# A change to a kernel

A Trainium2 kernel in raw Bass for eight cores. Each change is traced through the code before it is run; then its result is given, and at the end why.

## The inputs

From the reference program:

~~~python
kernel_name = 'mk_recurrent_d1_jaxref_1024_ef04f1'
~~~

The reference program's inputs, by name, type and shape, before any split over the cores:

~~~text
L0_attn_x: float32 [16, 2048, 1024]
L0_attn_norm1_w: float32 [1024]
L0_attn_norm2_w: float32 [1024]
L0_attn_dw_kernel: float32 [1024, 1, 4]
L0_attn_dw_bias: float32 [1024]
L0_attn_pw_w: float32 [1024, 1024]
L0_attn_pw_b: float32 [1024]
L0_attn_x_proj_w: float32 [160, 64]
L0_attn_dt_proj_w: float32 [64, 64]
L0_attn_dt_proj_b: float32 [64]
L0_attn_A_log: float32 [16, 48]
L0_attn_out_proj_w: float32 [1024, 1024]
L0_attn_out_proj_b: float32 [1024]
L0_attn_gate_w: float32 [2048, 1024]
L0_attn_up_w: float32 [2048, 1024]
L0_attn_down_w: float32 [1024, 2048]
L0_ffn_weight: float32 [1024, 1024]
L0_ffn_bias: float32 [1024]
~~~

## The kernel

This version passes the check below. Parts that the changes do not touch are left out, as marked.

~~~python
import contextlib
import numpy as np
import ml_dtypes
import concourse.bass as bass
import concourse.mybir as mybir
from concourse.ap import AP
from concourse.bass_utils import run_bass_kernel_spmd
F32 = mybir.dt.float32
BF16 = mybir.dt.bfloat16
AF = mybir.ActivationFunctionType
ALU = mybir.AluOpType
bf = ml_dtypes.bfloat16
BC, L, D = 2, 2048, 1024
H, DH, DS, DI = 16, 64, 48, 2048
NT = 6
TN = 1024
TS = 512
NC = BC * L // TN
# ... lines 19 to 36 left out
def build():
# ... lines 38 to 55 left out
    dint = lambda n, s, dt: nc.dram_tensor(n, s, dt, kind="Internal").ap()
    g_pw = dint("g_pw", [8, 128, 1024], BF16)
    g_op = dint("g_op", [8, 128, 1024], BF16)
    g_gu = dint("g_gu", [16, 128, 2048], BF16)
    g_dn = dint("g_dn", [8, 128, 2048], BF16)
    g_fq = dint("g_fq", [8, 128, 1024], BF16)
    g_dtw = dint("g_dtw", [8, 128, 1024], BF16)
    g_bcw = dint("g_bcw", [12, 128, 1024], BF16)
    g_dt = dint("g_dt", [NC, DH, H, TN], F32)
    g_du = dint("g_du", [NC, DH, H, TN], BF16)
    g_y = dint("g_y", [NC, 8, 128, TN], BF16)
# ... lines 67 to 72 stand in the diff
    wb = sbt("wb", [128, 2 * 3 * TN], BF16)
    hb = sbt("hb", [128, 3 * TN])
    mb = sbt("mb", [128, 4 * TN], BF16)
    bcl = sbt("bcl", [128, 24 * TN], BF16)
    cy = sbt("cy", [128, NJ])
    ysb = sbt("ysb", [128, TN], BF16)
# ... lines 79 to 82 left out
    wst = sbt("wst", [128, 4 * 2048], BF16)
    kdb = sbt("kdb", [128, 2 * 512])
    idf = sbt("idf", [128, 128])
# ... lines 86 to 100 left out
    py = nc.alloc_psum_tensor("py", [128, TN], F32)
    pg = nc.alloc_psum_tensor("pg", [128, 2 * 512], F32)
    def sl(t, c0, n, r0=0, rows=128):
        w = t.shape[1]
        return AP(t, r0 * w + c0, [[w, rows], [1, n]])
    def FA(c0, n=512):
        return sl(fa, c0, n)
    def BA(c0, n=512):
        return sl(ba, c0, n)
    def bank(q, n=512):
        return sl(pg, (q % 2) * 512, n)
    def col(c):
        return sl(cols, c, 1)
    C_PWB, C_DWK, C_DWB, C_N1, C_N2, C_OB, C_FB, C_DTB, C_A = (
# ... lines 115 to 130 left out
    def HXQ(n, c0=0, m=1024):
        return sl(mb, 1024 + c0, m) if n % 2 else BA(XQS + c0, m)
# ... lines 133 to 136 left out
    X1, A2, B2, C2, D2, E2, F2, G2, LNR, XSC = (
        0, 4096, 5120, 6144, 7168, 8192, 9216, 10240, 11264, 11776)
    Y_, XQ, H2, MID = 0, 0, 4096, 8192
# ... lines 140 to 150 stand in the diff
        START[ph] = max(pos, at)
        pos = START[ph] + LEN[ph[0]]
    def n_before(kind, ph):
# ... lines 154 to 160 stand in the diff
        skip = 24 if ph in (("F", 0), ("F", 1)) else 0
        Q0[ph], W0[ph] = nq - skip, nw
        LOAD_USE += [Q0[ph] + o for o in USES[ph[0]]]
# ... lines 164 to 181 stand in the diff
    def nat_at(step, n):
        return len(NATS) * (n - 1) + NATS.index(step) + 1
    def mixed(k):
        if k < 16:
            return ("dt" if k % 2 == 0 else "bc"), k // 2
# ... lines 187 to 202 stand in the diff
        return sl(bcl, 12288 + k * 512, 512) if v else BA(MID + k * 512)
    def TXSC(v):
        return sl(hb, 1024, 512) if v else FA(XSC)
# ... lines 206 to 212 stand in the diff
        return sl(pa, TN + (i % 2) * 512, 512)
    def uf_bank(i):
        return sl(py, (i % 2) * 512, 512)
    def done(e, q):
        e.wait_ge(s["ev%d" % (q % 2)], q // 2 + 1)
    def all_done(e, q):
        if q:
            e.wait_ge(s["ev0"], (q + 1) // 2)
        if q > 1:
            e.wait_ge(s["ev1"], q // 2)
# ... lines 223 to 244 left out
    def q_load(q, k, src, c0, n):
        if k >= 4:
            q.wait_ge(s["mm"], LOAD_USE[k - 4] + 1)
        q.dma_start(out=sl(wst, w_slot(k) + c0, n), in_=src
                    ).then_inc(s["ws%d" % (k % 4)], 16)
    def q_setup(q):
        for dst, src in ((cols, cols_in), (sel, t_sel), (idb, t_idb),
                         (idf, t_idf), (mask, t_mask)):
            q.dma_start(out=dst.ap(), in_=src).then_inc(s["c_ld"], 16)
        q.dma_start(out=sl(hb, 0, 1280), in_=xpR_in).then_inc(s["xp_ld"], 16)
# ... lines 255 to 317 left out
    def q_front(q, u):
        b, t0 = u // 4, (u % 4) * TS
        ph = ("F", u)
        w0 = W0[ph]
# ... lines 322 to 366 left out
    def q_rest(q, u):
        ph = ("F", u)
        w0 = W0[ph]
# ... lines 370 to 399 left out
    def q_out(q, u):
# ... lines 401 to 403 left out
        w0 = W0[ph]
# ... lines 405 to 415 left out
        q.wait_ge(s["xq_st"], 16 * 4 * (uf - 2))
        q.wait_ge(s["xsc_st0"], 16 * 2 * (uf - 2))
        q.wait_ge(s["xsc_st1"], 16 * 2 * (uf - 2))
        q.wait_ge(s["y_st"], 16 * 8 * (c + 1))
# ... lines 420 to 429 left out
        for o in range(8):
# ... lines 431 to 435 left out
            q.dma_start(out=FA(A2 + (o % 2) * 512), in_=g_xn[u, o]
                        ).then_inc(s["xn_ld%d" % (o % 2)], 16)
        yield 20
        q.wait_ge(s["mm"], Q0[ph] + 8)
# ... lines 440 to 449 left out
        for o in range(2):
            done(q, Q0[ph] + 6 + o)
            q.dma_start(out=FA(A2 + o * 512),
                        in_=xT_in[b, o * 128:(o + 1) * 128, t0:t0 + TS]
                        ).then_inc(s["xt_ld%d" % o], 16)
# ... lines 455 to 463 left out
    def q_out_store(q, u, b, t0, o):
        q.wait_ge(s["o_add"], 8 * u + o + 1)
        q.dma_start(out=out_t[b, o * 128:(o + 1) * 128, t0:t0 + TS],
                    in_=FA(G2 + (o % 2) * 512)
                    ).then_inc(s["o_st%d" % (o % 2)], 16)
        if o + 2 < 8:
            q.dma_start(out=FA(A2 + (o % 2) * 512),
# ... lines 471 to 544 stand in the diff
            dt_stored(q, 2 * c + 2)
        if dd >= 3:
            q.wait_ge(s["exp"], 6 * (dd - 2))
            q.wait_ge(s["w"], 2 * (dd - 2))
        q.dma_start(out=sl(dtr, (dd % 3) * TN, TN),
                    in_=AP(g_dt.tensor, (c * DH + d) * H * TN,
                           [[0, 8], [TN, 16], [1, TN]])
                    ).then_inc(s["rdt%d" % (dd % 3)], 16)
        q.dma_start(out=sl(dur, (dd % 3) * TN, TN),
                    in_=AP(g_du.tensor, (c * DH + d) * H * TN,
                           [[0, 8], [TN, 16], [1, TN]])
                    ).then_inc(s["rdu%d" % (dd % 3)], 16)
    def q_ystore(q, blk):
        q.wait_ge(s["y_ev"], 2 * blk + 2)
        q.dma_start(out=g_y[blk // 8, blk % 8], in_=ysb.ap()
                    ).then_inc(s["y_st"], 16)
    def sync_program(q):
        q_setup(q)
        in_order(q_head(q), (RT(0, d) for d in q_rest(q, 0)),
                 (RT(1, d) for d in q_rest(q, 1)))
# ... lines 565 to 571 stand in the diff
            if J % 48 == 6 and J > 6:
                q_ystore(q, J // 48 - 1)
            advance(bg, J)
        q_tail(q)
# ... lines 576 to 581 stand in the diff
            self.due = None
    def chain(make):
# ... lines 584 to 595 left out
    def t_free(t, q):
        if q >= 2:
            t.wait_ge(s["ev%d" % (q % 2)], q // 2)
# ... lines 599 to 609 left out
        q0 = Q0[("P", 0)]
# ... lines 611 to 655 left out
    def t_front(t, u):
        q0 = Q0[("F", u)]
        w0 = W0[("F", u)]
# ... lines 659 to 694 left out
    def t_rest(t, u):
        q0 = Q0[("F", u)]
        w0 = W0[("F", u)]
# ... lines 698 to 741 left out
    def t_out(t, u):
        q0 = Q0[("O", u)]
        w0 = W0[("O", u)]
        for o in range(8):
# ... lines 746 to 755 left out
            t.wait_ge(s["xn_ld%d" % (o % 2)], 16 * (n // 2 + 1))
# ... lines 757 to 770 left out
        for o in range(16):
            yield MD + 5 * o // 2 + 1
            w = w0 + 8 + o
            t.wait_ge(s["ws%d" % (w % 4)], 16 * (w // 4 + 1))
# ... lines 775 to 787 left out
        for o in range(8):
            yield DN + 7 * o // 2
            q, w = q0 + 41 + 2 * o, w0 + 24 + 2 * o
            t.wait_ge(s["ws%d" % (w % 4)], 16 * (w // 4 + 1))
            t_free(t, q)
            for k in range(16):
                if o == 0:
                    done(t, q0 + 10 + 2 * k)
                t.matmul(out=bank(q), lhsT=sl(wst, w_slot(w) + k * 128, 128),
                         rhs=BA(MID + k * 512), start=(k == 0), stop=False)
            t.matmul(out=bank(q), lhsT=id2.ap(), rhs=FA(X1 + o * 512),
# ... lines 799 to 802 left out
            t.wait_ge(s["ws%d" % (w % 4)], 16 * (w // 4 + 1))
            t_free(t, q)
            for k in range(8):
                ins = t.matmul(out=bank(q),
                               lhsT=sl(wst, w_slot(w) + k * 128, 128),
# ... lines 808 to 829 stand in the diff
            if o == 0:
                t.wait_ge(s["scan"], NT_ALL)
            ins = t.matmul(out=rms_bank(v), lhsT=ones.ap(), rhs=TSQ(v, o),
                           start=(o == 0), stop=(o == 7))
            if o < 7:
# ... lines 835 to 841 stand in the diff
        for k in range(8):
            if o == 0:
                t.wait_ge(s["th2"], 8 * v + k + 1)
            ins = t.matmul(out=gd_bank(i),
                           lhsT=sl(wst, w_slot(w) + k * 128, 128),
                           rhs=TH2(v, k), start=(k == 0), stop=(k == 7))
        ins.then_inc(s["mm"], 1)
        if i >= 2:
            t.wait_ge(s["tmid"], i - 1)
        for k in range(8):
            ins = t.matmul(out=uf_bank(i),
                           lhsT=sl(wst, w_slot(w) + 1024 + k * 128, 128),
# ... lines 854 to 860 stand in the diff
        else:
# ... lines 862 to 884 stand in the diff
            t_tail_out(t, 0, o)
        for o in range(4):
            t_tail_out(t, 1, o)
# ... lines 888 to 900 stand in the diff
        t.wait_ge(s["m"], J + 1)
        for hf in range(2):
            if first and J:
                t.wait_ge(s["y_ev"], 2 * (J // 48) - 1 + hf)
# ... lines 905 to 908 left out
    def tensor_program(t):
        t.wait_ge(s["c_ld"], 80)
        t.wait_ge(s["consts"], 8)
        t_expand(t)
# ... lines 913 to 919 stand in the diff
            if J >= 4:
                t_y(t, J - 4)
        t_tail(t)
    def a_expand(a):
# ... lines 924 to 926 left out
        for k in range(8):
            a.wait_ge(s["r_mm"], k + 1)
            a.activation(out=FA(R0 + k * 64, 64),
                         in_=sl(pg, (k % 2) * 512, 64), func=AF.Copy
                         ).then_inc(s["r_ev"], 1)
        a.wait_ge(s["consts"], 8)
    def a_prep(a):
        q0 = Q0[("P", 0)]
        for o in range(8):
            yield 3 * o + 11
            for hf in range(2):
# ... lines 938 to 941 left out
                a.activation(out=BA((o % 2) * 1024 + hf * 512), in_=bank(q),
                             func=AF.Copy).then_inc(s["ev%d" % (q % 2)], 1)
# ... lines 944 to 946 left out
    def a_head(a):
# ... lines 948 to 954 left out
        for n in range(9):
# ... lines 956 to 963 left out
            if n < 8:
                yield 8 * n + 1.7
                if n == 0:
                    a.activation(out=AP(fa, VT, [[FA_N, 128], [VW, 8], [1, 3]]),
                                 in_=zer.ap().rearrange("p (a b) -> p a b", a=8),
                                 func=AF.Copy).then_inc(s["hh"], 1)
# ... lines 970 to 987 left out
            if n < 8:
                yield 8 * n + 3.2
                step(n, 1, nc_(n, 3), nc_(n, 2), AF.Ln, scale=1.0 / D,
                     bias=sl(cst, 2, 1))
# ... lines 992 to 999 left out
            if n < 8:
# ... lines 1001 to 1003 left out
                step(n, 5, nc_(n, 8), nc_(n, 7), AF.Ln, scale=1.0 / D,
                     bias=sl(kcst, 0, 1))
                step(n, 6, nc_(n, 9), nc_(n, 8), AF.Exp, scale=-0.5)
    def a_front(a, u):
        ph = ("F", u)
        q0 = Q0[ph]
# ... lines 1010 to 1013 left out
        def xq(i):
# ... lines 1015 to 1024 left out
            a.activation(out=BA(QB, 1024), in_=FA(QF, 1024), func=AF.Identity,
                         bias=sl(cst, 1, 1)).then_inc(s["axq"], 1)
# ... lines 1027 to 1036 left out
        for i in range(4):
# ... lines 1038 to 1078 left out
            a.activation(out=X, in_=X, func=AF.Identity, scale=nc_(i, 4),
                         bias=nc_(i, 5)).then_inc(s["a_nat"], 1)
# ... lines 1081 to 1117 left out
    def a_rest(a, u):
        q0 = Q0[("F", u)]
# ... lines 1120 to 1131 left out
        for o in range(8):
# ... lines 1133 to 1137 left out
            a.activation(out=BA(UC + o * 512), in_=bank(q), func=AF.Identity,
                         bias=col(C_DWB + o)).then_inc(s["ev%d" % (q % 2)], 1)
# ... lines 1140 to 1150 left out
        for o in range(8):
# ... lines 1152 to 1161 left out
            a.activation(out=FA(XH + o * 512), in_=bank(q), func=AF.Identity,
                         bias=col(C_PWB + o)).then_inc(s["xh"], 1)
            a.activation(out=BA(XHB + o * 512), in_=bank(q), func=AF.Identity,
                         bias=col(C_PWB + o)).then_inc(s["ev%d" % (q % 2)], 1)
        for k in range(20):
# ... lines 1167 to 1188 left out
            a.activation(out=sa, in_=bank(q), func=AF.Abs,
                         bias=col(C_DTB + i)).then_inc(s["sp"], 1)
# ... lines 1191 to 1194 left out
            a.activation(out=sr, in_=bank(q), func=AF.Relu,
                         bias=col(C_DTB + i)
                         ).then_inc(s["ev%d" % (q % 2)], 1)
# ... lines 1198 to 1201 left out
    def a_out(a, u):
        q0 = Q0[("O", u)]
        for o in range(8):
# ... lines 1205 to 1207 left out
            a.activation(out=FA(X1 + o * 512), in_=bank(q), func=AF.Identity,
                         bias=col(C_OB + o)).then_inc(s["ev%d" % (q % 2)], 1)
# ... lines 1210 to 1219 left out
        a.activation(out=FA(LNR), in_=bank(q), func=AF.Ln, bias=sl(kcst, 0, 1)
                     ).then_inc(s["rms"], 1)
        a.wait_ge(s["rms"], 2 * u + 1)
        a.activation(out=bank(q), in_=FA(LNR), func=AF.Exp, scale=-0.5
                     ).then_inc(s["rms"], 1)
# ... lines 1225 to 1232 left out
        for o in range(8):
# ... lines 1234 to 1238 left out
            a.activation(out=FA(D2 + (o % 2) * 512), in_=bank(q), func=AF.Copy,
                         scale=0.5).then_inc(s["ev%d" % (q % 2)], 1)
            yield DN + 7 * o // 2 + 4
            done(a, q0 + 42 + 2 * o)
            a.activation(out=FA(C2 + (o % 2) * 512),
                         in_=FA(B2 + (o % 2) * 512), func=AF.Tanh,
                         scale=sl(hws, o, 1), bias=sl(hfb, o, 1)
                         ).then_inc(s["zt"], 1)
            a.activation(out=FA(E2 + (o % 2) * 512),
# ... lines 1248 to 1260 stand in the diff
        a.wait_ge(s["mm"], TQ["rms", v, 0] + 1)
        a.activation(out=TLNR(v), in_=rms_bank(v), func=AF.Ln,
                     bias=sl(kcst, 0, 1)).then_inc(s["trms"], 1)
        a.wait_ge(s["trms"], 2 * v + 1)
# ... lines 1265 to 1278 stand in the diff
        a.activation(out=FA(E2 + (j % 2) * 512), in_=FA(B2 + (j % 2) * 512),
                     func=AF.Silu, scale=sl(hws, o, 1), bias=col(C_FB + o)
                     ).then_inc(s["tz"], 1)
    def a_tail(a):
        a_tail_sq(a, 0)
# ... lines 1284 to 1293 stand in the diff
            a.wait_ge(s["rdt%d" % (dd % 3)], 16 * (dd // 3 + 1))
        if J >= 2:
            a.wait_ge(s["scan"], J - 1)
        a.activation(out=sl(pa, (J % 2) * TN, TN), in_=sl(dtr, (dd % 3) * TN, TN),
                     func=AF.Exp, scale=col(C_A + ti)).then_inc(s["exp"], 1)
    def a_carry(a, J):
        a.wait_ge(s["scan"], J + 1)
        a.activation(out=sl(cy, J % NJ, 1), in_=sl(hb, (J % 3) * TN + TN - 1, 1),
                     func=AF.Copy).then_inc(s["cy"], 1)
    def a_yevac(a, B_):
        a.wait_ge(s["ymm"], 48 * (B_ + 1))
        if B_:
            a.wait_ge(s["y_st"], 16 * B_)
        for hf in range(2):
            a.activation(out=sl(ysb, hf * 512, 512), in_=sl(py, hf * 512, 512),
                         func=AF.Copy).then_inc(s["y_ev"], 1)
    def scalar_program(a):
        a_expand(a)
        in_order(a_head(a), (RT(0, d) + 3.5 for d in a_rest(a, 0)),
# ... lines 1313 to 1319 stand in the diff
                a_carry(a, J - 2)
            if J % 48 == 3 and J > 3:
                a_yevac(a, J // 48 - 1)
            advance(bg, J)
        a_yevac(a, NC * 8 - 1)
        a_tail(a)
    def v_setup(v):
# ... lines 1327 to 1333 left out
        v.tensor_tensor(out=kcol.ap().rearrange("p (a b) -> p a b", a=8),
# ... lines 1335 to 1337 left out
                        op=ALU.mult).then_inc(s["consts"], 1)
        v.tensor_scalar(out=hfb.ap(), in0=sl(cols, C_FB, 8), scalar1=0.5,
                        scalar2=None, op0=ALU.mult).then_inc(s["half"], 1)
        v.tensor_scalar(out=id2.ap(), in0=idf.ap(), scalar1=2.0, scalar2=None,
                        op0=ALU.mult).then_inc(s["consts"], 1)
# ... lines 1343 to 1347 left out
    def v_prep(v):
        for o in range(8):
# ... lines 1350 to 1359 left out
            v.tensor_scalar(out=sl(hws, o, 1), in0=sl(wq, 1, 1), scalar1=0.5,
                            scalar2=None, op0=ALU.mult).then_inc(s["wq"], 1)
# ... lines 1362 to 1364 left out
            v.tensor_scalar(out=w, in0=w, scalar1=sl(wq, 2, 1), scalar2=RND,
                            op0=ALU.mult, op1=ALU.add).then_inc(s["wq"], 1)
            v.wait_ge(s["wq"], 6 * o + 5)
            if o >= 2:
                v.wait_ge(s["mm"], Q0[("P", 0)] + 2 * (o - 1))
# ... lines 1370 to 1429 left out
        q0 = Q0[("F", u)]
# ... lines 1431 to 1464 left out
    def v_out(v, u):
        q0 = Q0[("O", u)]
        q = q0 + 8
        for o in range(8):
# ... lines 1469 to 1475 left out
            else:
                ins.then_inc(s["ev%d" % (q % 2)], 1)
        for o in range(16):
# ... lines 1479 to 1482 left out
            v.scalar_tensor_tensor(out=FA(D2 + (o % 2) * 512),
                                   in0=FA(C2 + (o % 2) * 512), scalar=1.0,
                                   in1=bank(q), op0=ALU.add, op1=ALU.mult
                                   ).then_inc(s["ev%d" % (q % 2)], 1)
# ... lines 1487 to 1489 left out
            v.tensor_tensor(out=BA(MID + o * 512), in0=FA(D2 + (o % 2) * 512),
                            in1=bank(q + 1), op=ALU.mult
                            ).then_inc(s["ev%d" % ((q + 1) % 2)], 1)
        for o in range(10):
            n = 8 * u + o
            if o < 8:
# ... lines 1496 to 1502 left out
                v.tensor_tensor(out=FA(B2 + (o % 2) * 512), in0=bank(q + 1),
                                in1=FA(XSC), op=ALU.mult
                                ).then_inc(s["ev%d" % ((q + 1) % 2)], 1)
# ... lines 1506 to 1509 left out
            if k < 8:
                v.wait_ge(s["zt"], 2 * n + 2)
                v.scalar_tensor_tensor(out=FA(E2 + (k % 2) * 512),
                                       in0=FA(C2 + (k % 2) * 512), scalar=1.0,
                                       in1=FA(E2 + (k % 2) * 512), op0=ALU.add,
                                       op1=ALU.mult).then_inc(s["og"], 1)
            if k:
                p = (k - 1) % 2
                v.wait_ge(s["xt_ld%d" % p], 16 * ((n - 1) // 2 + 1))
                if n >= 3:
                    v.wait_ge(s["o_st%d" % p], 16 * ((n - 1) // 2))
                v.wait_ge(s["og"], 2 * n)
                v.tensor_tensor(out=FA(G2 + p * 512), in0=FA(F2 + p * 512),
                                in1=FA(A2 + p * 512), op=ALU.add
                                ).then_inc(s["o_add"], 1)
            if k < 8:
                v.wait_ge(s["og"], 2 * n + 1)
                done(v, q0 + 41 + 2 * k)
                if k >= 2:
                    v.wait_ge(s["o_add"], n - 1)
                v.tensor_tensor(out=FA(F2 + (k % 2) * 512),
                                in0=FA(E2 + (k % 2) * 512),
                                in1=FA(D2 + (k % 2) * 512), op=ALU.mult
                                ).then_inc(s["og"], 1)
# ... lines 1534 to 1549 stand in the diff
        for o in range(8):
            v.scalar_tensor_tensor(out=TH2(h, o), in0=TX1(h, o),
                                   scalar=col(C_N2 + o), in1=rms_bank(h),
# ... lines 1553 to 1577 stand in the diff
        v.wait_ge(s["tdn"], j + 1)
        v.wait_ge(s["o_add"], n - 1)
        v.tensor_tensor(out=FA(F2 + (j % 2) * 512),
                        in0=FA(E2 + (j % 2) * 512), in1=FA(D2 + (j % 2) * 512),
                        op=ALU.mult).then_inc(s["tf"], 1)
        v.wait_ge(s["xt_ld%d" % (j % 2)], 16 * (n // 2 + 1))
        v.wait_ge(s["o_st%d" % (j % 2)], 16 * (n // 2))
        v.wait_ge(s["tf"], j + 1)
        v.tensor_tensor(out=FA(G2 + (j % 2) * 512), in0=FA(F2 + (j % 2) * 512),
                        in1=FA(A2 + (j % 2) * 512), op=ALU.add
                        ).then_inc(s["o_add"], 1)
# ... lines 1589 to 1601 stand in the diff
                v_tail_sum(v, j - 1)
        v_tail_sum(v, 15)
    def v_w(v, G):
# ... lines 1605 to 1612 left out
        v.tensor_tensor(
# ... lines 1614 to 1617 left out
            op=ALU.mult).then_inc(s["w"], 1)
    def v_scan(v, J):
# ... lines 1620 to 1629 left out
        v.tensor_tensor_scan(
# ... lines 1631 to 1633 left out
            op0=ALU.mult, op1=ALU.add).then_inc(s["scan"], 1)
# ... lines 1635 to 1648 left out
    def vector_program(v):
        v_setup(v)
        in_order(v_head(v), (RT(0, d) for d, _ in v_rest(v, 0)),
# ... lines 1652 to 1658 stand in the diff
            if J % 3 == 1 and J // 3 + 1 < NT_ALL // 3:
                v_w(v, J // 3 + 1)
# ... lines 1661 to 1665 left out
    def g_cast(g, i):
        if i < 8:
            g.dma_start(out=g_op[i], in_=op_f[i]).then_inc(s["op_cast"], 16)
# ... lines 1669 to 1674 left out
    def g_expand(g):
        g.wait_ge(s["c_ld"], 80)
        g.wait_ge(s["consts"], 8)
        for k in range(8):
            g.wait_ge(s["r_ev"], k + 1)
            g.tensor_tensor(
# ... lines 1681 to 1684 left out
                op=ALU.mult).then_inc(s["e_dt"], 1)
        g.wait_ge(s["xp_ld"], 48)
        for k in range(8):
            g.tensor_tensor(
# ... lines 1689 to 1693 left out
                op=ALU.mult).then_inc(s["e_bc"], 1)
    def g_m(g, J):
# ... lines 1696 to 1701 left out
        g.tensor_tensor(out=sl(mb, (J % 4) * TN, TN),
                        in0=sl(hb, (J % 3) * TN, TN),
                        in1=sl(bcl, ((c % 2) * 12 + 6 + ti) * TN, TN),
                        op=ALU.mult).then_inc(s["m"], 1)
    def gpsimd_program(g):
        g_casts(g)
        g_expand(g)
        for J in range(NT_ALL):
            if J % NJ == 0:
                front_done(g, 2 * (J // NJ) + 2)
            g_m(g, J)
# ... lines 1713 to 1719 stand in the diff
        "c_ld xp_ld consts half a_exp acol r_mm r_ev e_dt e_bc ew_st "
        "pw_cast op_cast gu_cast dn_cast fw_ld0 fw_ld1 wq fq_st0 fq_st1 "
        "mm ev0 ev1 ws0 ws1 ws2 ws3 x_ld0 x_ld1 a_nat vq axq xn_st "
        "xq_st halo xh sp dt du y_ld xn_ld0 xn_ld1 sq sq_mm rms h2 th "
        "xq_ld xsc_ld zt og xt_ld0 xt_ld1 o_add o_st0 o_st1 rdt0 rdt1 rdt2 "
        "rdu0 rdu1 rdu2 exp w scan cy m ymm y_ev y_st xsc_st0 xsc_st1 dt_st0 "
# ... lines 1726 to 1785 left out
~~~

## The check

Each version is built for the chip and then run in the instruction-level simulator with its race detector on. The run must end, and the outputs must be finite and agree with the reference within bounds. A version can fail by a data race, a semaphore race, a deadlock, NaN or inf, wrong values, a read of memory that it has not written, or a refusal by the build. The simulator fills memory that was never written with NaN and refuses most reads of bytes that still belong to an earlier tile.

## Change 1, to the kernel above

~~~diff
--- before.py
+++ after.py
@@ -67,6 +67,7 @@
     g_xn = dint("g_xn", [NS, 8, 128, TS], F32)
     g_xq = dint("g_xq", [NS, 8, 128, TS], BF16)
     g_xsc = dint("g_xsc", [NS, TS], F32)
+    g_z = dint("g_z", [16, 128, TS], F32)
     sbt = lambda n, s, dt=F32: nc.alloc_sbuf_tensor(n, s, dt)
     dtr = sbt("dtr", [128, 3 * TN])
     dur = sbt("dur", [128, 3 * TN], BF16)
@@ -140,11 +141,11 @@
     PLAN = [(("P", 0), 8), (("F", 2), 0), (("F", 3), 0), (("F", 4), 328),
             (("F", 5), 0), (("O", 0), 0), (("O", 1), 0), (("F", 6), 0),
             (("F", 7), 0), (("O", 2), 0), (("O", 3), 0), (("O", 4), 1170),
-            (("O", 5), 0)]
+            (("O", 5), 0), (("T", 0), 0)]
     ORDER = [("F", 0), ("F", 1)] + [ph for ph, _ in PLAN]
-    NPROD = {"F": 60, "O": 57, "P": 16}
-    NLOAD = {"F": 28, "O": 40, "P": 0}
-    LEN = {"F": 100, "O": 116, "P": 44}
+    NPROD = {"F": 60, "O": 57, "P": 16, "T": 32}
+    NLOAD = {"F": 28, "O": 40, "P": 0, "T": 16}
+    LEN = {"F": 100, "O": 116, "P": 44, "T": 134}
     NT_ALL = NC * NJ
     START, pos = {}, 0
     for ph, at in PLAN:
@@ -154,7 +155,8 @@
         return sum(x[0] == kind for x in ORDER[:ORDER.index(ph)])
     USES = {"F": [32 + o for o in range(28)],
             "O": ([o for o in range(8)] + [10 + 2 * o for o in range(16)]
-                  + [41 + o for o in range(16)]), "P": []}
+                  + [41 + o for o in range(16)]), "P": [],
+            "T": [2 * o + 1 for o in range(16)]}
     Q0, W0, LOAD_USE = {}, {}, []
     nq = nw = 0
     for ph in ORDER:
@@ -164,18 +166,21 @@
         nq += NPROD[ph[0]] - skip
         nw += NLOAD[ph[0]]
     QT0 = nq
+    GSEQ = ([(0, o) for o in range(4)] + [(1, o) for o in range(4)]
+            + [(v, o) for o in range(4, 16) for v in range(2)])
+    GI = {x: i for i, x in enumerate(GSEQ)}
     TSEQ = ([("out", 0, o) for o in range(8)]
             + [("out", 1, o) for o in range(4)] + [("rms", 0, 0)]
             + [("out", 1, o) for o in range(4, 8)]
-            + [(k, 0, o) for o in range(2) for k in ("g", "u")]
+            + [(k, v, o) for v, o in GSEQ[:2] for k in ("g", "u")]
             + [("rms", 1, 0)]
-            + [(k, 0, o) for o in range(2, 16) for k in ("g", "u")]
-            + [(k, 1, o) for o in range(16) for k in ("g", "u")]
-            + [(k, v, o) for v in range(2) for o in range(8)
-               for k in ("dn", "ffn")])
+            + [(k, v, o) for v, o in GSEQ[2:] for k in ("g", "u")]
+            + [("dn", v, o) for o in range(8) for v in range(2)])
     TQ = {x: nq + i for i, x in enumerate(TSEQ)}
-    TL = [x for x in TSEQ if x[0] not in ("rms", "g")]
-    TW = {x: nw + i for i, x in enumerate(TL)}
+    TL = ([("out", 1, 7)] + [("u", 1, o) for o in range(16)]
+          + [("dn", 1, o) for o in range(8)])
+    TW = {(x[0], x[2]): nw + i for i, x in enumerate(TL)}
+    W_OUT = TW["out", 7]
     LOAD_USE += [TQ[x] for x in TL]
     NATS = ("sum", "nmu", "sq", "lnv", "rstd", "nmr", "xn", "ms1", "ms2",
             "lr", "r1", "v")
@@ -187,16 +192,12 @@
         return "bc", k - 8
     def w_slot(k):
         return (k % 4) * 2048
-    def TY(v, k):
-        if k == 7:
-            return sl(ysb, v * TS, TS)
-        return sl(bcl, k * 512, 512) if v else BA(Y_ + k * 512)
+    def XP(v, o):
+        return FA((B2 if v else X1) + o * 512)
     def TX1(v, o):
         if v == 0:
             return FA(X1 + o * 512)
         return sl(dtr, o * 512, 512) if o < 6 else sl(hb, (o - 6) * 512, 512)
-    def TXQ(v, k, n=512):
-        return sl(bcl, 4096 + k * 512, n) if v else BA(XQ + k * 512, n)
     def TH2(v, k):
         return sl(bcl, 8192 + k * 512, 512) if v else BA(H2 + k * 512)
     def TMID(v, k):
@@ -206,7 +207,9 @@
     def TLNR(v):
         return sl(hb, 1536, 512) if v else FA(LNR)
     def TSQ(v, o):
-        return FA(F2 + (o % 4) * 512) if v else FA(B2 + o * 512)
+        return FA(F2 + (o % 4) * 512)
+    def TZ(j):
+        return sl(hb, 2048 + (j % 2) * 512, 512)
     def rms_bank(v):
         return sl(pa, v * 512, 512)
     def gd_bank(i):
@@ -471,74 +474,100 @@
                         in_=xT_in[b, (o + 2) * 128:(o + 3) * 128,
                                   t0:t0 + TS]
                         ).then_inc(s["xt_ld%d" % (o % 2)], 16)
+    def q_early(q):
+        q0, w0 = Q0[("T", 0)], W0[("T", 0)]
+        yield -8
+        q.wait_ge(s["mm"], q0)
+        q.wait_ge(s["xq_st"], 16 * 4 * 6)
+        for v in range(2):
+            q.dma_start(out=BA(v * 4096, 4096).rearrange(
+                            "p (a b) -> p a b", a=8),
+                        in_=AP(g_xq.tensor, (6 + v) * 8 * 128 * TS,
+                               [[TS, 128], [128 * TS, 8], [1, TS]])
+                        ).then_inc(s["zq%d" % v], 16)
+        for o in range(4):
+            q_load(q, w0 + o, g_fq[o], 0, 1024)
+        for o in range(8):
+            yield 4 * o + 9
+            for v in range(2):
+                done(q, q0 + 2 * o + v)
+                q.dma_start(out=g_z[2 * o + v], in_=XP(v, o)
+                            ).then_inc(s["z_st"], 16)
+            if o + 4 < 8:
+                q_load(q, w0 + o + 4, g_fq[o + 4], 0, 1024)
+            else:
+                q_load(q, w0 + o + 4, g_op[o - 4], 0, 1024)
+        yield TP - 3
+        q.wait_ge(s["mm"], q0 + 16)
+        q.wait_ge(s["y_st"], 16 * 31)
+        q.wait_ge(s["o_add"], 48)
+        for v in range(2):
+            q.dma_start(out=BA(v * 4096, 3584).rearrange(
+                            "p (a b) -> p a b", a=7),
+                        in_=AP(g_y.tensor, 3 * 8 * 128 * TN + v * TS,
+                               [[TN, 128], [128 * TN, 7], [1, TS]])
+                        ).then_inc(s["ty_ld%d" % v], 16)
+        for i in range(16):
+            o, v = i // 2, i % 2
+            if i >= 2:
+                yield TP + 2 * i - 2
+                q.wait_ge(s["mm"], q0 + 16 + i - 1)
+            q.dma_start(out=FA(A2 + v * 512), in_=g_xn[6 + v, o]
+                        ).then_inc(s["xn_ld%d" % v], 16)
+            if v and 1 <= o <= 4:
+                q_load(q, w0 + 11 + o, g_op[o + 3], 0, 1024)
     def q_tail_xt(q, j):
-        u, o = 6 + j // 8, j % 8
-        q.dma_start(out=FA(A2 + (o % 2) * 512),
+        u, o = 6 + j % 2, j // 2
+        q.dma_start(out=FA(A2 + (j % 2) * 512),
                     in_=xT_in[u // 4, o * 128:(o + 1) * 128,
                               (u % 4) * TS:(u % 4 + 1) * TS]
-                    ).then_inc(s["xt_ld%d" % (o % 2)], 16)
+                    ).then_inc(s["xt_ld%d" % (j % 2)], 16)
+    def q_tail_z(q, j):
+        q.dma_start(out=TZ(j), in_=g_z[j]).then_inc(s["tzl%d" % (j % 2)], 16)
     def q_tail_store(q, j):
-        u, o = 6 + j // 8, j % 8
+        u, o = 6 + j % 2, j // 2
         q.wait_ge(s["o_add"], 48 + j + 1)
         q.dma_start(out=out_t[u // 4, o * 128:(o + 1) * 128,
                               (u % 4) * TS:(u % 4 + 1) * TS],
-                    in_=FA(G2 + (o % 2) * 512)
-                    ).then_inc(s["o_st%d" % (o % 2)], 16)
+                    in_=FA(G2 + (j % 2) * 512)
+                    ).then_inc(s["o_st%d" % (j % 2)], 16)
         if j + 2 < 16:
             q_tail_xt(q, j + 2)
-    def q_tail_xq(q, v):
-        q.dma_start(out=TXQ(v, 0, 4096).rearrange("p (a b) -> p a b", a=8),
-                    in_=AP(g_xq.tensor, (6 + v) * 8 * 128 * TS,
-                           [[TS, 128], [128 * TS, 8], [1, TS]])
-                    ).then_inc(s["txq%d" % v], 16)
-        q.dma_start(out=TXSC(v), in_=AP(g_xsc.tensor, (6 + v) * TS,
+    def q_tail(q):
+        q.wait_ge(s["mm"], LOAD_USE[W_OUT - 4] + 1)
+        q.dma_start(out=sl(wst, w_slot(W_OUT), 1024).rearrange(
+                        "p (a b) -> p a b", a=8),
+                    in_=AP(g_op.tensor, 7 * 128,
+                           [[1024, 128], [128 * 1024, 8], [1, 128]])
+                    ).then_inc(s["ws%d" % (W_OUT % 4)], 16)
+        for o in range(3):
+            q_load(q, TW["u", o], g_gu[o], 0, 2048)
+        q.wait_ge(s["mm"], QT0)
+        q_tail_xt(q, 0)
+        q_tail_xt(q, 1)
+        q.dma_start(out=TXSC(0), in_=AP(g_xsc.tensor, 6 * TS,
                                         [[0, 128], [1, TS]])
-                    ).then_inc(s["txs%d" % v], 16)
-    def q_tail_y(q, v):
-        dst = sl(bcl, 0, 3584) if v else BA(Y_, 3584)
-        q.dma_start(out=dst.rearrange("p (a b) -> p a b", a=7),
-                    in_=AP(g_y.tensor, 3 * 8 * 128 * TN + v * TS,
-                           [[TN, 128], [128 * TN, 7], [1, TS]])
-                    ).then_inc(s["ty_ld%d" % v], 16)
-    def q_tail(q):
+                    ).then_inc(s["txs0"], 16)
+        q.wait_ge(s["z_st"], 256)
+        q.wait_ge(s["m"], NT_ALL)
+        q.dma_start(out=TXSC(1), in_=AP(g_xsc.tensor, 7 * TS,
+                                        [[0, 128], [1, TS]])
+                    ).then_inc(s["txs1"], 16)
+        q_tail_z(q, 0)
+        q_tail_z(q, 1)
+        for o in range(3, 16):
+            q_load(q, TW["u", o], g_gu[o], 0, 2048)
         for o in range(4):
-            q_load(q, TW["out", 0, o], g_op[o], 0, 1024)
-        q.wait_ge(s["mm"], QT0)
-        all_done(q, QT0)
-        q.wait_ge(s["o_add"], 48)
-        q.wait_ge(s["y_st"], 16 * 31)
-        q_tail_y(q, 0)
-        for i in range(16):
-            v, o = i // 8, i % 8
-            if i >= 2:
-                q.wait_ge(s["tx"], i - 1)
-            q.dma_start(out=FA(A2 + (o % 2) * 512), in_=g_xn[6 + v, o]
-                        ).then_inc(s["xn_ld%d" % (o % 2)], 16)
-            if i >= 4:
-                q_load(q, TW["out", v, o], g_op[o], 0, 1024)
-            if i == 3:
-                q.wait_ge(s["m"], NT_ALL)
-                q.wait_ge(s["w"], NT_ALL // 3)
-                q_tail_y(q, 1)
-                q_tail_xq(q, 1)
-        q.wait_ge(s["mm"], TQ["out", 0, 7] + 1)
-        q_tail_xq(q, 0)
-        for o in range(16):
-            q_load(q, TW["u", 0, o], g_gu[o], 0, 2048)
-            if o == 4:
-                q.wait_ge(s["tx"], 16)
-                q_tail_xt(q, 0)
-                q_tail_xt(q, 1)
-        for o in range(16):
-            q_load(q, TW["u", 1, o], g_gu[o], 0, 2048)
+            q_load(q, TW["dn", o], g_dn[o], 0, 2048)
         for j in range(16):
-            v, o = j // 8, j % 8
-            q_load(q, TW["dn", v, o], g_dn[o], 0, 2048)
-            q_load(q, TW["ffn", v, o], g_fq[o], 0, 1024)
-            if j >= 4:
-                q_tail_store(q, j - 4)
-        for j in range(12, 16):
-            q_tail_store(q, j)
+            if j + 2 < 16:
+                q.wait_ge(s["tb"], j + 1)
+                q_tail_z(q, j + 2)
+            if j % 2 and j // 2 + 4 < 8:
+                q_load(q, TW["dn", j // 2 + 4], g_dn[j // 2 + 4], 0, 2048)
+            if j:
+                q_tail_store(q, j - 1)
+        q_tail_store(q, 15)
     def q_rep(q, dd):
         c, d = dd // DH, dd % DH
         if d == 0:
@@ -565,7 +594,7 @@
         q_rep(q, 0)
         q_rep(q, 1)
         bg = chain({"P": lambda u: q_prep(q), "F": lambda u: q_front(q, u),
-                    "O": lambda u: q_out(q, u)})
+                    "O": lambda u: q_out(q, u), "T": lambda u: q_early(q)})
         for J in range(NT_ALL):
             if J % NT == 0 and J // NT + 2 < NC * DH:
                 q_rep(q, J // NT + 2)
@@ -576,6 +605,7 @@
         for i in range(2):
             q.wait_ge(s["o_st%d" % i], 64 * NS)
     MD, DN = 30, 74
+    TP = 97
     class Stage:
         def __init__(self, gen):
             self.gen = gen
@@ -808,22 +838,50 @@
                                rhs=BA(XQ + k * 512), start=(k == 0),
                                stop=(k == 7))
             ins.then_inc(s["mm"], 1)
+    def t_early(t):
+        q0, w0 = Q0[("T", 0)], W0[("T", 0)]
+        for o in range(8):
+            w = w0 + o
+            for v in range(2):
+                yield 4 + 4 * o + 2 * v
+                q = q0 + 2 * o + v
+                if o == 0:
+                    t.wait_ge(s["zq%d" % v], 16)
+                t.wait_ge(s["ws%d" % (w % 4)], 16 * (w // 4 + 1))
+                t_free(t, q)
+                for k in range(8):
+                    ins = t.matmul(out=bank(q),
+                                   lhsT=sl(wst, w_slot(w) + k * 128, 128),
+                                   rhs=BA(v * 4096 + k * 512),
+                                   start=(k == 0), stop=(k == 7))
+                ins.then_inc(s["mm"], 1)
+        for i in range(16):
+            o, v = i // 2, i % 2
+            yield TP + 2 * i
+            q, w = q0 + 16 + i, w0 + 8 + o
+            if o == 0:
+                t.wait_ge(s["ty_ld%d" % v], 16)
+            t.wait_ge(s["ws%d" % (w % 4)], 16 * (w // 4 + 1))
+            t_free(t, q)
+            for k in range(7):
+                t.matmul(out=bank(q), lhsT=sl(wst, w_slot(w) + k * 128, 128),
+                         rhs=BA(v * 4096 + k * 512), start=(k == 0),
+                         stop=False)
+            t.wait_ge(s["xn_ld%d" % v], 16 * ((48 + i) // 2 + 1))
+            t.matmul(out=bank(q), lhsT=idf.ap(), rhs=FA(A2 + v * 512),
+                     start=False, stop=True).then_inc(s["mm"], 1)
     def t_tail_out(t, v, o):
-        i, w = 8 * v + o, TW["out", v, o]
-        if o == 0:
-            t.wait_ge(s["ty_ld%d" % v], 16)
-        t.wait_ge(s["ws%d" % (w % 4)], 16 * (w // 4 + 1))
+        i = 8 * v + o
+        if i == 0:
+            t.wait_ge(s["ws%d" % (W_OUT % 4)], 16 * (W_OUT // 4 + 1))
+            t.wait_ge(s["y_ev"], 2 * NC * 8)
         if i >= 2:
             t.wait_ge(s["tx"], i - 1)
         else:
             all_done(t, QT0)
-        for k in range(8):
-            if i == 0 and k == 7:
-                t.wait_ge(s["y_ev"], 2 * NC * 8)
-            ins = t.matmul(out=bank(i),
-                           lhsT=sl(wst, w_slot(w) + k * 128, 128),
-                           rhs=TY(v, k), start=(k == 0), stop=(k == 7))
-        ins.then_inc(s["mm"], 1)
+        t.matmul(out=bank(i), lhsT=sl(wst, w_slot(W_OUT) + o * 128, 128),
+                 rhs=sl(ysb, v * TS, TS), start=True, stop=True
+                 ).then_inc(s["mm"], 1)
     def t_tail_rms(t, v):
         for o in range(8):
             t.wait_ge(s["tsq"], 8 * v + o + 1)
@@ -835,7 +893,7 @@
                 ins.then_inc(s["tsm"], 1)
         ins.then_inc(s["mm"], 1)
     def t_tail_gu(t, v, o):
-        i, w = 16 * v + o, TW["u", v, o]
+        i, w = GI[v, o], TW["u", o]
         t.wait_ge(s["ws%d" % (w % 4)], 16 * (w // 4 + 1))
         if i >= 2:
             t.wait_ge(s["tg"], i - 1)
@@ -854,7 +912,7 @@
                            rhs=TH2(v, k), start=(k == 0), stop=(k == 7))
         ins.then_inc(s["mm"], 1)
     def t_tail_dn(t, v, o):
-        j, w = 8 * v + o, TW["dn", v, o]
+        j, w = 2 * o + v, TW["dn", o]
         t.wait_ge(s["ws%d" % (w % 4)], 16 * (w // 4 + 1))
         if j >= 2:
             t.wait_ge(s["tdn"], j - 1)
@@ -862,23 +920,10 @@
             t.wait_ge(s["tg"], 31 + j)
         for k in range(16):
             if o == 0:
-                t.wait_ge(s["tmid"], 16 * v + k + 1)
+                t.wait_ge(s["tmid"], GI[v, k] + 1)
             ins = t.matmul(out=gd_bank(j),
                            lhsT=sl(wst, w_slot(w) + k * 128, 128),
                            rhs=TMID(v, k), start=(k == 0), stop=(k == 15))
-        ins.then_inc(s["mm"], 1)
-        w = TW["ffn", v, o]
-        if o == 0:
-            t.wait_ge(s["txq%d" % v], 16)
-        t.wait_ge(s["ws%d" % (w % 4)], 16 * (w // 4 + 1))
-        if j >= 2:
-            t.wait_ge(s["tb"], j - 1)
-        else:
-            t.wait_ge(s["tmid"], 31 + j)
-        for k in range(8):
-            ins = t.matmul(out=uf_bank(j),
-                           lhsT=sl(wst, w_slot(w) + k * 128, 128),
-                           rhs=TXQ(v, k), start=(k == 0), stop=(k == 7))
         ins.then_inc(s["mm"], 1)
     def t_tail(t):
         for o in range(8):
@@ -888,13 +933,13 @@
         t_tail_rms(t, 0)
         for o in range(4, 8):
             t_tail_out(t, 1, o)
-        for o in range(2):
-            t_tail_gu(t, 0, o)
+        for v, o in GSEQ[:2]:
+            t_tail_gu(t, v, o)
         t_tail_rms(t, 1)
-        for i in range(2, 32):
-            t_tail_gu(t, i // 16, i % 16)
+        for v, o in GSEQ[2:]:
+            t_tail_gu(t, v, o)
         for j in range(16):
-            t_tail_dn(t, j // 8, j % 8)
+            t_tail_dn(t, j % 2, j // 2)
     def t_y(t, J):
         d8, ti = (J // NT) % 8, J % NT
         first, last = (d8 == 0 and ti == 0), (d8 == 7 and ti == NT - 1)
@@ -913,7 +958,7 @@
         in_order(t_head(t), (RT(0, d) for d in t_rest(t, 0)),
                  (RT(1, d) for d in t_rest(t, 1)))
         bg = chain({"P": lambda u: t_prep(t), "F": lambda u: t_front(t, u),
-                    "O": lambda u: t_out(t, u)})
+                    "O": lambda u: t_out(t, u), "T": lambda u: t_early(t)})
         for J in range(NT_ALL + 4):
             if J < NT_ALL:
                 advance(bg, J)
@@ -1248,13 +1293,37 @@
                          in_=FA(B2 + (o % 2) * 512), func=AF.Identity,
                          scale=sl(hws, o, 1), bias=sl(hfb, o, 1)
                          ).then_inc(s["zt"], 1)
+    def a_early(a):
+        q0 = Q0[("T", 0)]
+        for i in range(16):
+            q = q0 + i
+            yield 4 + 2 * i + 1
+            a.wait_ge(s["mm"], q + 1)
+            if i == 0:
+                a.wait_ge(s["o_add"], 48)
+            a.activation(out=XP(i % 2, i // 2), in_=bank(q), func=AF.Copy
+                         ).then_inc(s["ev%d" % (q % 2)], 1)
+        for i in range(16):
+            q = q0 + 16 + i
+            yield TP + 2 * i + 1
+            a.wait_ge(s["mm"], q + 1)
+            if i == 0:
+                a.wait_ge(s["z_st"], 256)
+            a.activation(out=XP(i % 2, i // 2), in_=bank(q), func=AF.Identity,
+                         bias=col(C_OB + i // 2)
+                         ).then_inc(s["ev%d" % (q % 2)], 1)
     def a_tail_sq(a, v):
         for o in range(8):
-            a.wait_ge(s["tx"], 8 * v + o + 1)
-            if o == 0:
+            i = 8 * v + o
+            a.wait_ge(s["tx"], i + 1)
+            if i == 0:
                 a.wait_ge(s["o_add"], 48)
-            if v and o >= 4:
-                a.wait_ge(s["tsm"], 7 + o - 3)
+                for p in range(2):
+                    a.wait_ge(s["o_st%d" % p], 64 * 6)
+            if i == 11:
+                a.wait_ge(s["mm"], TQ["rms", 0, 0] + 1)
+            elif i >= 4:
+                a.wait_ge(s["tsm"], 7 * ((i - 4) // 8) + (i - 4) % 8 + 1)
             a.activation(out=TSQ(v, o), in_=TX1(v, o), func=AF.Square
                          ).then_inc(s["tsq"], 1)
     def a_tail_rms(a, v):
@@ -1265,14 +1334,16 @@
         a.activation(out=rms_bank(v), in_=TLNR(v), func=AF.Exp, scale=-0.5
                      ).then_inc(s["trms"], 1)
     def a_tail_gate(a, v, o):
-        i = 16 * v + o
+        i = GI[v, o]
         a.wait_ge(s["mm"], TQ["g", v, o] + 1)
+        if i == 0:
+            a.wait_ge(s["tx"], 16)
         if i >= 2:
             a.wait_ge(s["tmid"], i - 1)
         a.activation(out=FA(C2 + (i % 2) * 512), in_=gd_bank(i), func=AF.Silu
                      ).then_inc(s["tg"], 1)
-    def a_tail_z(a, v, o):
-        j = 8 * v + o
+    def a_tail_z(a, j):
+        o = j // 2
         a.wait_ge(s["tb"], j + 1)
         if j >= 2:
             a.wait_ge(s["tf"], j - 1)
@@ -1284,10 +1355,10 @@
         a_tail_rms(a, 0)
         a_tail_sq(a, 1)
         a_tail_rms(a, 1)
-        for i in range(32):
-            a_tail_gate(a, i // 16, i % 16)
+        for v, o in GSEQ:
+            a_tail_gate(a, v, o)
         for j in range(16):
-            a_tail_z(a, j // 8, j % 8)
+            a_tail_z(a, j)
     def a_exp(a, J):
         dd, ti = J // NT, J % NT
         if ti == 0:
@@ -1313,7 +1384,7 @@
                  (RT(1, d) + 3.5 for d in a_rest(a, 1)))
         a.wait_ge(s["acol"], 1)
         bg = chain({"P": lambda u: a_prep(a), "F": lambda u: a_front(a, u),
-                    "O": lambda u: a_out(a, u)})
+                    "O": lambda u: a_out(a, u), "T": lambda u: a_early(a)})
         for J in range(NT_ALL):
             a_exp(a, J)
             if J >= 2 and ((J - 2) // NJ) % 2 == 0:
@@ -1534,16 +1605,11 @@
     def v_tail_x1(v, h, o):
         i = 8 * h + o
         v.wait_ge(s["mm"], TQ["out", h, o] + 1)
-        if i == 0:
-            v.wait_ge(s["o_add"], 48)
         if i == 8:
             v.wait_ge(s["exp"], NT_ALL)
             v.wait_ge(s["m"], NT_ALL)
-        v.wait_ge(s["xn_ld%d" % (o % 2)], 16 * ((48 + i) // 2 + 1))
-        v.scalar_tensor_tensor(out=TX1(h, o), in0=bank(i),
-                               scalar=col(C_OB + o),
-                               in1=FA(A2 + (o % 2) * 512), op0=ALU.add,
-                               op1=ALU.add).then_inc(s["tx"], 1)
+        v.tensor_tensor(out=TX1(h, o), in0=bank(i), in1=XP(h, o), op=ALU.add
+                        ).then_inc(s["tx"], 1)
     def v_tail_h2(v, h):
         v.wait_ge(s["trms"], 2 * h + 2)
         v.wait_ge(s["tx"], 8 * h + 8)
@@ -1553,25 +1619,25 @@
                                    op0=ALU.mult, op1=ALU.mult
                                    ).then_inc(s["th2"], 1)
     def v_tail_mid(v, h, o):
-        i = 16 * h + o
+        i = GI[h, o]
         v.wait_ge(s["tg"], i + 1)
         v.wait_ge(s["mm"], TQ["u", h, o] + 1)
         v.tensor_tensor(out=TMID(h, o), in0=FA(C2 + (i % 2) * 512),
                         in1=uf_bank(i), op=ALU.mult).then_inc(s["tmid"], 1)
     def v_tail_dn(v, j):
-        h, o = j // 8, j % 8
+        h, o = j % 2, j // 2
+        v.wait_ge(s["txs%d" % h], 16)
+        v.wait_ge(s["tzl%d" % h], 16 * (j // 2 + 1))
+        if j >= 2:
+            v.wait_ge(s["tz"], j - 1)
+        v.scalar_tensor_tensor(out=FA(B2 + h * 512), in0=TZ(j),
+                               scalar=2.0, in1=TXSC(h), op0=ALU.mult,
+                               op1=ALU.mult).then_inc(s["tb"], 1)
         v.wait_ge(s["mm"], TQ["dn", h, o] + 1)
         if j >= 2:
             v.wait_ge(s["tf"], j - 1)
-        v.tensor_tensor(out=FA(D2 + (j % 2) * 512), in0=gd_bank(j),
+        v.tensor_tensor(out=FA(D2 + h * 512), in0=gd_bank(j),
                         in1=TX1(h, o), op=ALU.add).then_inc(s["tdn"], 1)
-        v.wait_ge(s["mm"], TQ["ffn", h, o] + 1)
-        v.wait_ge(s["txs%d" % h], 16)
-        if j >= 2:
-            v.wait_ge(s["tz"], j - 1)
-        v.scalar_tensor_tensor(out=FA(B2 + (j % 2) * 512), in0=uf_bank(j),
-                               scalar=2.0, in1=TXSC(h), op0=ALU.mult,
-                               op1=ALU.mult).then_inc(s["tb"], 1)
     def v_tail_sum(v, j):
         n = 48 + j
         v.wait_ge(s["tz"], j + 1)
@@ -1589,13 +1655,12 @@
     def v_tail(v):
         for i in range(16):
             v_tail_x1(v, i // 8, i % 8)
-            if i == 12:
-                v_tail_h2(v, 0)
-        for o in range(2):
-            v_tail_mid(v, 0, o)
+        v_tail_h2(v, 0)
+        for h, o in GSEQ[:2]:
+            v_tail_mid(v, h, o)
         v_tail_h2(v, 1)
-        for i in range(2, 32):
-            v_tail_mid(v, i // 16, i % 16)
+        for h, o in GSEQ[2:]:
+            v_tail_mid(v, h, o)
         for j in range(16):
             v_tail_dn(v, j)
             if j:
@@ -1652,7 +1717,7 @@
                  (RT(1, d) for d, _ in v_rest(v, 1)))
         v.wait_ge(s["e_bc"], 8)
         bg = v_chain({"P": lambda u: v_prep(v), "F": lambda u: v_front(v, u),
-                      "O": lambda u: v_out(v, u)})
+                      "O": lambda u: v_out(v, u), "T": lambda u: iter(())})
         v_w(v, 0)
         for J in range(NT_ALL):
             v_advance(bg, min(J + 2, NT_ALL - 1), J % 3 == 1)
@@ -1713,7 +1778,7 @@
             if J < NJ and J % 8 == 4:
                 g_cast(g, J // 8)
     names = (
-        "tx tsq tsm trms th2 tg tmid tdn tb tz tf ty_ld0 ty_ld1 txq0 txq1 "
+        "tx tsq tsm trms th2 tg tmid tdn tb tz tf ty_ld0 ty_ld1 zq0 zq1 z_st tzl0 tzl1 "
         "txs0 txs1 "
         "hx_ld0 hx_ld1 hx_ld2 hv1 hv2 hv3 ha hpe hev hh hxn0 hxn1 hxq0 hxq1 "
         "hxsc0 hxsc1 "
~~~

### Trace

1. Hunks in order.
- `g_z` DRAM [16,128,512] F32 is added.
- `PLAN` gains `("T",0)`; `NPROD`, `NLOAD`, `LEN` and `USES` gain T (32 products, 16 loads, length 134).
- `GSEQ`, `GI`, `TSEQ`, `TL`, `TW` and `W_OUT` give a new tail order; each tail weight now serves both halves.
- `XP` (FA from X1 or B2) and `TZ` (hb 2048..3071) are new, `TY` and `TXQ` go, and `TSQ` now uses F2..G2 (four slots) for both halves.
- Sync: `q_early` is new and `q_tail` rewritten; semaphores zq0/1, z_st, tzl0/1, ty_ld0/1.
- `TP = 97`.
- TensorE: `t_early`; `t_tail_out` cut to one matmul; ffn is removed from `t_tail_dn`.
- ScalarE: `a_early`, new `a_tail_sq` waits, gate order by `GSEQ`.
- VectorE: `v_tail_x1` adds `XP`; `v_tail_dn` reads `TZ`; empty T stage.
- Chains on four engines gain T; names change.

2. Weight ring in T. `q_early` loads w0..w0+3 = g_fq[0..3]. Trips o=0..3 load w0+4..7 = g_fq[4..7], and o=4..7 load w0+8..11 = g_op[0..3]. The second loop loads w0+11+o for o=1..4, which is w0+12..15 = g_op[4..7]. The uses `2 * o + 1` are the v=1 products: fq o at q0+2o+1, op o at q0+16+2o+1. Each `q_load` waits `LOAD_USE[k - 4] + 1`, so no slot is refilled while v=1 still needs it. This closes.

3. W_OUT load. The pattern starts at 7*128 with steps 1024 (partition), 131072 (o) and 1. It gathers K-block 7 of each g_op[o], and `t_tail_out` takes `w_slot(W_OUT) + o * 128`. Early products sum k=0..6 from g_y chunk 3, add xn through `idf`, and ScalarE adds the C_OB bias. The tail adds k=7 from `ysb` after `y_ev` 64. The sum is complete.

4. Does `XP` overwrite live data? XP(1,·) covers FA 5120..9215 (B2..E2), and XP(0,·) covers 0..4095. `a_early` waits `o_add` 48 at i=0, after O5's last use. The second pass waits `z_st` 256, when all sixteen stores have finished reading. BA 0..8191 is loaded after `mm` q0, and the first 3584 columns of each half are reloaded after `mm` q0+16. It closes.

5. Does `TSQ` collide? G2 is read by output stores and F2 by VectorE's adds; `a_tail_sq` waits `o_add` 48 and both `o_st` at 64*6, which is four stores of 16 for six units. Slot reuse: i=4 waits tsm 1, i=8 waits 5, i=10 waits 7, i=11 waits the rms mm count, i=12 waits 8. Each is the matmul that read the slot's earlier square. It closes.

6. Does `TZ` collide with the scan? hb 2048..3071 is the third scan buffer, and 1535 % 3 = 2, so it is the last one used. `q.wait_ge(s["m"], NT_ALL)` precedes the load, and m comes after that scan. Later loads wait `tb` j+1. TXSC(1), hb 1024..1535, follows the same wait. It closes.

7. Tail cycle? The first two gu products precede rms 1. The gates on ScalarE follow rms 1, and the third gu waits `tg`. Vector runs sixteen x1 adds, then h2(0). Trms 2 needs only rms 0, placed after out(1,3). Weights u0..u3 occupy four slots, and u4 waits (u,1,0), eighth in `GSEQ`. In the dn loop, sync at j waits tb j+1, which vector gives before sum j. No cycle appears.

8. Does the T phase fit the schedule? By `START[ph] = max(pos, at)` and `pos = START[ph] + LEN[ph[0]]`:
- P starts at 8 and ends at 52; F2 ends at 152; F3 at 252.
- F4 starts at 328 and ends at 428; F5 ends at 528.
- O0 ends at 644; O1 at 760.
- F6 ends at 860; F7 at 960.
- O2 ends at 1076; O3 at 1192.
- O4 starts at max(1192, 1170) = 1192 and ends at 1308; O5 ends at 1424.

T therefore starts at 1424, and 1424+134 = 1558.

9. The loop length. 48 tile steps make one y block and eight blocks make a chunk (`g_y[blk // 8, blk % 8]`, `48 * (B_ + 1)`), so NJ = 384 and NT_ALL = 1536. `advance(bg, J)` is called for J up to 1535, which is offset 111 of T. The constants 134 and 97 suit a start of 1402: 1402+134 = 1536, and 1402+94 = 1496, just past the ystore of block 30 at J=1494. That start would need O4 at 1170, but 1192 is greater.

10. What is emitted by offset 111?
- `t_early` yields `TP + 2 * i` = 97+2i, so i = 0..7 only; i=8 is due at 113 and i=15 at 127.
- `a_early` yields 98+2i, so i = 0..6.
- `q_early` yields 95+2i, so i up to 8.

Sync's `y_st` 16*31 wait falls at J=1518, after the ystore at 1494, so that wait is satisfiable.

11. Is there a drain? After the loop, sync goes to `q_tail(q)`, scalar to `a_yevac` and `a_tail(a)`, tensor to `t_tail(t)`. No printed call exhausts `bg`. The bodies of `chain` and `advance` are left out, so a flush inside them at the last J cannot be excluded. In the earlier plan everything ended by 1424, so none was needed.

12. Consequence without a drain. Tensor issues 8 of the 16 second-half products, so `mm` stops at q0+24 before the tail. `q_tail` first waits `LOAD_USE[W_OUT - 4] + 1` = q0+26, so sync stops there and never loads W_OUT. `t_tail_out` at i=0 waits ws for `W_OUT // 4 + 1`, whose count also lacks the skipped T loads. Tensor thus adds no `mm`, and sync and tensor wait on each other for ever. ScalarE's missing evacuations also leave `all_done(t, QT0)` short.

13. Other places. g_z writes are ordered before their reads by `z_st` 256. A2 reloads in `q_tail` follow `mm` QT0, after the xn matmuls. Engine rules hold: PSUM is read only by ScalarE and VectorE, and `v_tail_x1` takes one PSUM input, which the Trainium skill allows at most. No space problem is visible; only DRAM grows.

14. Weighing. The data paths close. The phase placement does not: T starts at 1424, not 1402, and its last 16 offsets lie beyond J=1535. On the printed lines the unfinished stages leave `mm` short and sync and tensor stop for ever. The doubt is a flush in the omitted `advance`. The forecast is a deadlock.

Verdict before the run: it deadlocks (chance of passing: 36 in 100).

### Result

The version deadlocked.

~~~text
DeadlockException: Deadlock detected!
simulate(): machine quiescent with 5 timeline(s) still parked — deadlock:
  Core 0: PE waits for SP, SP waits for PE.
  Core 0: PE is stuck at I-16304 (EventSemaphore, just after kernel.py:950): ws0 (Sem159) is 1920 and must be >= 1936. SP I-3268 (DMACopy, kernel.py:538) would add 16, but comes 1 instruction after I-3267, where SP is stuck; 6 more instructions would add to it.
  Core 0: SP is stuck at I-3267 (EventSemaphore, just before kernel.py:538): mm (Sem156) is 814 and must be >= 816. PE I-16308 (Matmult, kernel.py:882) would add 1, but comes 4 instructions after I-16304, where PE is stuck; 97 more instructions would add to it.
  Core 0: ACT is stuck at I-25915 (EventSemaphore, just after kernel.py:1379): tx (Sem100) is 0 and must be >= 1. DVE I-35281 (TensorTensor, kernel.py:1611) would add 1, but comes 1 instruction after I-35280, where DVE is stuck; 15 more instructions would add to it.
  Core 0: PL is stuck at I-40872 (EventSemaphore, just after kernel.py:1767): barrier_Pool_Activation_PE_DVE_SP_gather (Sem96) is 0 and must be >= 4. ACT I-40863 (Drain, just after kernel.py:1350) would add 1, but comes 197 instructions after I-25915, where ACT is stuck; 3 more instructions would add to it.
  Core 0: DVE is stuck at I-35280 (EventSemaphore, just before kernel.py:1611): mm (Sem156) is 814 and must be >= 823. PE I-16308 (Matmult, kernel.py:882) would add 1, but comes 4 instructions after I-16304, where PE is stuck; 97 more instructions would add to it.
~~~

## Trying a fix

Steps 8 to 12 found it: T starts at 1424 and the loops stop at offset 111. SP's needed `mm` 816 is q0+26, with q0 = 790; 814 is q0+24. PE's `ws0` 1936 is the W_OUT load behind SP's wait. The remaining T steps on sync, tensor and scalar need a drain before the tail.

~~~diff
--- before.py
+++ after.py
@@ -602,4 +602,6 @@
                 q_ystore(q, J // 48 - 1)
             advance(bg, J)
+        for J in range(NT_ALL, BG_END):
+            advance(bg, J)
         q_tail(q)
         for i in range(2):
@@ -607,4 +609,5 @@
     MD, DN = 30, 74
     TP = 97
+    BG_END = START[("T", 0)] + LEN["T"]
     class Stage:
         def __init__(self, gen):
@@ -965,4 +968,6 @@
             if J >= 4:
                 t_y(t, J - 4)
+        for J in range(NT_ALL, BG_END):
+            advance(bg, J)
         t_tail(t)
     def a_expand(a):
@@ -1393,4 +1398,6 @@
                 a_yevac(a, J // 48 - 1)
             advance(bg, J)
+        for J in range(NT_ALL, BG_END):
+            advance(bg, J)
         a_yevac(a, NC * 8 - 1)
         a_tail(a)
~~~

`BG_END` is 1558 and the last T offset is 128, so all three engines finish T before their tails. `mm` then reaches 822, and the W_OUT load can go out. Tensor drains after its last `t_y`, while scalar's drained evacuations need nothing from its last `a_yevac`, so no new cycle appears. The risks are the left-out body of `advance` and a tail race that the deadlock hid; both look smaller than the gain. Chance of passing: 82 in 100.

The patched version passed the check.

The pass confirms that issuing the rest of T on the three engines clears the deadlock, and that the left-out `advance` works past the loop. It does not show how a chip behaves, as the patched version was not run on one. The patch cures the fault. T's last eight products and last nine evacuations are now issued after the loops, since `TP` and `LEN` still reach past `NT_ALL`.

## Why change 1 failed

The deciding rule is that a background stage is emitted only if its offset falls due no later than the last `advance(bg, J)`; a tail that counts on its `mm` has to follow that work. `START[ph] = max(pos, at)` gives no warning when a phase runs past `NT_ALL`. Before the change the last planned phase ended at 1424, inside the loop. A chip would hang as well (not run): these are plain semaphore waits, and each can be met only by instructions that stand behind the other engine's wait.

The trace in hindsight. The forecast was right. Steps 8 to 10 and the `mm` counts of step 12 decided it, by the start at 1424, offset 111 and the eight products.

Step 7 is false at "eighth in `GSEQ`": `GI[1, 0]` is 4, so (1,0) is fifth. Step 12 is false at "whose count also lacks the skipped T loads": ws0 is 1920 = 120·16, every earlier load on that slot; only the W_OUT load is missing. The one T weight load that was skipped, w0+15 at offset 113, belongs to ws3. Step 14 is false at "its last 16 offsets": 1558 − 1536 = 22 offsets lie beyond the loop.

Step 11 left open a flush in the left-out bodies of `chain` and `advance`. The deadlock settles that nothing flushed the stages, and the eight issued products show that an offset equal to the limit is still issued. The run of the patched version found no fault in the data paths closed by steps 2 to 7.

To carry over. When a phase is appended to a schedule advanced by a fixed loop, add up the start positions by hand and check that the last yield of each engine's generator falls inside the loop, or is drained after it, because later waits count on that work.
